# A change to a kernel

A Trainium2 kernel in Tile for eight cores. Each change is traced through the code before it is run; then its result is given, and at the end why.

## The reference

~~~python
import numpy as np
import jax
import jax.numpy as jnp
def _softmax(x, axis=-1):
    return jax.nn.softmax(x, axis=axis)
def _gelu(x):
    return jax.nn.gelu(x, approximate=True)
def _silu(x):
    return jax.nn.silu(x)
def _sigmoid(x):
    return jax.nn.sigmoid(x)
def _layernorm(x, axis=-1, eps=1e-05):
    m = jnp.mean(x, axis=axis, keepdims=True)
    v = jnp.var(x, axis=axis, keepdims=True)
    return (x - m) / jnp.sqrt(v + eps)
def _scatter_add(tgt, idx, src, axis=0):
    return tgt.at[idx].add(src)
def _segment_sum(src, seg, n):
    return jax.ops.segment_sum(src, seg, n)
kernel_name = 'mk_cond_resid_d1_seqx_r4_8652c8'
def setup_float32(seed: int=0):
    np.random.seed(seed)
    _w = jnp.asarray
    def _rec_inputs():
        import jax
        import jax.numpy as jnp
        _rk = jax.random.key(0)
        x = 0.0001044 + 1 * jax.random.normal(jax.random.fold_in(_rk, 1), (32, 256, 256), jnp.float32)
        _lenS = 256 - jax.random.randint(jax.random.fold_in(_rk, 7), (32,), 0, max(1, 256 // 4) + 1, jnp.int32)
        _lenS2 = 256 - jax.random.randint(jax.random.fold_in(_rk, 8), (32,), 0, max(1, 256 // 4) + 1, jnp.int32)
        cond_1024 = 0.00141218 + 0.997886 * jax.random.normal(jax.random.fold_in(_rk, 11), (32, 256), jnp.float32)
        return (x, cond_1024)
    x, cond_1024 = _rec_inputs()
    def _L0_cond_setup():
        import jax, jax.numpy as jnp
        import numpy as np
        B, T, C = (64, 128, 256)
        key = jax.random.key(0)
        ks = jax.random.split(key, 17)
        s_in = 1.0 / np.sqrt(C)
        def lin(kw, kb, fan_in):
            s = 1.0 / np.sqrt(fan_in)
            W = jax.random.uniform(kw, (C, fan_in), jnp.float32, -s, s)
            b = jax.random.uniform(kb, (C,), jnp.float32, -s, s)
            return (W, b)
        Wxz, bxz = lin(ks[0], ks[1], C)
        Whz, bhz = lin(ks[2], ks[3], C)
        Wxr, bxr = lin(ks[4], ks[5], C)
        Whr, bhr = lin(ks[6], ks[7], C)
        Wxh, bxh = lin(ks[8], ks[9], C)
        Whh, bhh = lin(ks[10], ks[11], C)
        Whq, bhq = lin(ks[12], ks[13], C)
        X = jax.random.normal(ks[14], (B, T, C), jnp.float32)
        h0 = jax.random.normal(ks[15], (B, C), jnp.float32)
        return {'X': X, 'h0': h0, 'Wxz': Wxz, 'bxz': bxz, 'Whz': Whz, 'bhz': bhz, 'Wxr': Wxr, 'bxr': bxr, 'Whr': Whr, 'bhr': bhr, 'Wxh': Wxh, 'bxh': bxh, 'Whh': Whh, 'bhh': bhh, 'Whq': Whq, 'bhq': bhq}
    _L0_cond_all = _L0_cond_setup()
    _L0_cond_in = {k: v for k, v in _L0_cond_all.items() if k in ('Wxz', 'bxz', 'Whz', 'bhz', 'Wxr', 'bxr', 'Whr', 'bhr', 'Wxh', 'bxh', 'Whh', 'bhh', 'Whq', 'bhq')}
    del _L0_cond_all
    return {'x': x, 'cond_1024': cond_1024, 'L0_cond_Wxz': _L0_cond_in['Wxz'], 'L0_cond_bxz': _L0_cond_in['bxz'], 'L0_cond_Whz': _L0_cond_in['Whz'], 'L0_cond_bhz': _L0_cond_in['bhz'], 'L0_cond_Wxr': _L0_cond_in['Wxr'], 'L0_cond_bxr': _L0_cond_in['bxr'], 'L0_cond_Whr': _L0_cond_in['Whr'], 'L0_cond_bhr': _L0_cond_in['bhr'], 'L0_cond_Wxh': _L0_cond_in['Wxh'], 'L0_cond_bxh': _L0_cond_in['bxh'], 'L0_cond_Whh': _L0_cond_in['Whh'], 'L0_cond_bhh': _L0_cond_in['bhh'], 'L0_cond_Whq': _L0_cond_in['Whq'], 'L0_cond_bhq': _L0_cond_in['bhq']}
def reference_float32(x, cond_1024, L0_cond_Wxz, L0_cond_bxz, L0_cond_Whz, L0_cond_bhz, L0_cond_Wxr, L0_cond_bxr, L0_cond_Whr, L0_cond_bhr, L0_cond_Wxh, L0_cond_bxh, L0_cond_Whh, L0_cond_bhh, L0_cond_Whq, L0_cond_bhq):
    import jax
    import jax.numpy as jnp
    def _L0_cond_ref(X, h0, Wxz, bxz, Whz, bhz, Wxr, bxr, Whr, bhr, Wxh, bxh, Whh, bhh, Whq, bhq):
        import jax, jax.numpy as jnp
        import numpy as np
        B, T, C = (64, 128, 256)
        Xz = jnp.einsum('btc,hc->tbh', X, Wxz) + bxz
        Xr = jnp.einsum('btc,hc->tbh', X, Wxr) + bxr
        Xh = jnp.einsum('btc,hc->tbh', X, Wxh) + bxh
        def step(H, xs):
            xz, xr, xh = xs
            Z = jax.nn.sigmoid(xz + H @ Whz.T + bhz)
            R = jax.nn.sigmoid(xr + H @ Whr.T + bhr)
            H_tilda = jnp.tanh(xh + R * H @ Whh.T + bhh)
            H_new = Z * H + (1.0 - Z) * H_tilda
            Y = H_new @ Whq.T + bhq
            return (H_new, Y)
        _, Ys = jax.lax.scan(step, h0, (Xz, Xr, Xh))
        return jnp.transpose(Ys, (1, 0, 2))
    x = x + _L0_cond_ref(x, cond_1024, L0_cond_Wxz, L0_cond_bxz, L0_cond_Whz, L0_cond_bhz, L0_cond_Wxr, L0_cond_bxr, L0_cond_Whr, L0_cond_bhr, L0_cond_Wxh, L0_cond_bxh, L0_cond_Whh, L0_cond_bhh, L0_cond_Whq, L0_cond_bhq)
    return x
_drawn_inputs = setup_float32
def setup_float32(seed=0):
    import zlib
    import numpy as np
    out = dict(_drawn_inputs(seed))
    spreads = {}
    factors = {'L0_cond_bxz': 21.65,
     'L0_cond_Whz': 3.845,
     'L0_cond_bhz': 23.279,
     'L0_cond_Wxr': 8.0,
     'L0_cond_bxr': 64.0,
     'L0_cond_Whr': 40.972,
     'L0_cond_bhr': 64.0,
     'L0_cond_bxh': 3.155,
     'L0_cond_bhh': 3.53}
    for name, (base, spread) in spreads.items():
        noise = np.random.default_rng([zlib.crc32(name.encode()), seed]).standard_normal(out[name].shape)
        drawn = base * np.exp(spread * noise) if base else spread * noise
        out[name] = jnp.asarray(drawn.astype(out[name].dtype))
    for name, factor in factors.items():
        out[name] = (out[name] * factor).astype(out[name].dtype)
    return out
def setup_inputs():
    return {k: jnp.asarray(v).astype(jnp.bfloat16) for k, v in setup_float32(0).items()}
def reference(**inputs):
    out = reference_float32(**{k: v.astype(jnp.float32) for k, v in inputs.items()})
    return jax.tree.map(lambda v: v.astype(jnp.bfloat16), out)
~~~

## The kernel

This version passes the check below.

~~~python
import contextlib
from concourse import mybir
from concourse.libnrt import CoreAddress, get_dma_mask_from_physical, logical_to_physical_core_id
from concourse.masks import make_identity
K_ITERS = 7
TOL = 3 * 2.0**-6
NB = 4
T = 256
TP = 258
P = 128
CORES = ("core_a", "core_b", "hbm")
def input_shard_spec():
    return {"x": (CORES, None, None), "cond_1024": (CORES, None)}
def kernel(tc, ins, outs):
    nc = tc.nc
    bf16, f32 = mybir.dt.bfloat16, mybir.dt.float32
    AF, ALU = mybir.ActivationFunctionType, mybir.AluOpType
    x, cond, out = ins["x"], ins["cond_1024"], outs[0]
    w = {g: ins["L0_cond_W" + g] for g in ("xz", "xr", "xh", "hz", "hr", "hh", "hq")}
    bias = {g: ins["L0_cond_b" + g] for g in ("xz", "hz", "xr", "hr", "xh", "hh", "hq")}
    with contextlib.ExitStack() as ctx:
        const = ctx.enter_context(tc.sbuf_pool(name="const", bufs=1))
        work = ctx.enter_context(tc.sbuf_pool(name="work", bufs=4))
        zpool = ctx.enter_context(tc.psum_pool(name="zpool", bufs=1))
        rpool = ctx.enter_context(tc.psum_pool(name="rpool", bufs=2))
        hpool = ctx.enter_context(tc.psum_pool(name="hpool", bufs=2))
        ident = const.tile([P, P], bf16, name="ident")
        ones = const.tile([P, T], bf16, name="ones")
        warm = const.tile([P, 1], f32, name="warm")
        wtile = const.tile([P, T], bf16, name="wtile")
        nc.vector.memset(wtile[:], 0.0)
        b2 = {g: const.tile([P, T], bf16, name="b2" + g) for g in "zhr"}
        for g in "zhr":
            nc.vector.memset(b2[g][:], 0.0)
        nc.vector.memset(warm[:], 0.0)
        nc.vector.memset(ones[:], 1.0)
        cond_sb = const.tile([NB, T], bf16, name="cond_sb")
        bq_sb = const.tile([P, T], bf16, name="bq_sb")
        nc.vector.memset(bq_sb[:], 0.0)
        make_identity(nc, ident[:])
        for g in "hr":
            for i in range(2):
                nc.gpsimd.dma_start(out=b2[g][i : i + 1, :], in_=bias["xh"[i] + g][None, :])
        x_sb = const.tile([P, NB, 2, T], bf16, name="x_sb")
        def load_x(b):
            nc.sync.dma_start(out=x_sb[:, b], in_=x[b].rearrange("(j p) c -> p j c", p=P))
        wT = {g: const.tile([P, 2, T], bf16, name="wT_" + g) for g in w}
        xT = [const.tile([P, 2, T], bf16, name=f"xT{b}") for b in range(NB)]
        nc.scalar.dma_start_transpose(out=wT["xz"][:], in_=w["xz"][:, :])
        for i in range(2):
            nc.scalar.dma_start(out=b2["z"][i : i + 1, :], in_=bias["xh"[i] + "z"][None, :])
        nc.scalar.dma_start(out=cond_sb[:], in_=cond[:, :])
        nc.scalar.activation(warm[:], warm[:], AF.Sigmoid)
        for dst, src in ((xT[0], x[0]), (wT["xh"], w["xh"]), (xT[1], x[1]), (wT["xr"], w["xr"]), (xT[2], x[2]),
                         (wT["hz"], w["hz"]), (wT["hh"], w["hh"]), (xT[3], x[3]), (wT["hr"], w["hr"]),
                         (wT["hq"], w["hq"])):
            nc.sync.dma_start_transpose(out=dst[:], in_=src[:, :])
        nc.sync.dma_start(out=bq_sb[0:1, :], in_=bias["hq"][None, :])
        for b in range(NB):
            load_x(b)
        Zt = [const.tile([P, 2, TP], f32, name=f"Zt{b}") for b in range(NB)]
        bt = [const.tile([P, 2, TP], f32, name=f"bt{b}") for b in range(NB)]
        Hb = [[const.tile([P, 2, TP], bf16, name=f"H{b}_{i}") for i in range(2)] for b in range(NB)]
        mine = [const.tile([P, 2 * T], bf16, name=f"mine{b}") for b in range(NB)]
        every = [const.tile([P, 7, 2 * T], bf16, name=f"every{b}") for b in range(NB)]
        bT = const.tile([P, 2, 1], f32, name="bT")
        btmp = const.tile([P, 2, 2], f32, name="btmp")
        xg = {}
        for b in range(NB):
            nc.vector.memset(Zt[b][:, :, 0 : TP : TP - 1], 0.0)
            nc.vector.memset(bt[b][:, :, TP - 1 : TP], 0.0)
        def zbank(b, dt=f32):
            return zpool.tile([P, 2, T], dt, name=f"pz{b}")
        def rbank(dt=f32, shape=(P, 2, T)):
            return rpool.tile(list(shape), dt, name="rbank")
        def hbank(dt=f32):
            return hpool.tile([P, 2, T], dt, name="hbank")
        def seed_z(batches):
            pb = rbank(bf16, (P, 2, 8))
            for k in range(2):
                nc.tensor.transpose(pb[:, k, 0:2], b2["z"][0:2, k * P : (k + 1) * P], ident[0:2, 0:2])
            nc.vector.tensor_copy(btmp[:], pb[:, :, 0:2])
            nc.vector.tensor_add(bT[:], btmp[:, :, 0:1], btmp[:, :, 1:2])
            for b in batches:
                nc.vector.tensor_copy(pz[b][:], bT[:].to_broadcast([P, 2, T]))
        def setup_h0():
            pc = rbank(bf16, (P, 2, 8))
            for k in range(2):
                nc.tensor.transpose(pc[:, k, 0:NB], cond_sb[:, k * P : (k + 1) * P], ident[0:NB, 0:NB])
            for b in range(NB):
                nc.vector.tensor_copy(bt[b][:, :, 0:1], pc[:, :, b : b + 1])
        def accumulate(ps, parts, fresh):
            for o in range(2):
                sl = slice(o * P, (o + 1) * P)
                for n, (lhsT, rhs) in enumerate(parts):
                    nc.tensor.matmul(ps[:, o, :], lhsT(sl), rhs(o), start=fresh and o == 0 and n == 0,
                                     stop=n == len(parts) - 1, skip_group_check=True)
        def proj(g, src):
            return [(lambda sl, k=k: wT[g][:, k, sl], lambda o, k=k: src[:, k, :]) for k in range(2)]
        def bias_rows(g):
            return [(lambda sl: b2[g][:, sl], lambda o: ones[:])]
        def xg_seed(g, b):
            return [(lambda sl: ident[:], lambda o: xg[g, b][:, o, :])]
        zcs, hts, Ds, Rs, RHs, phs = {}, {}, {}, {}, {}, {}
        def xz(b):
            if b:
                accumulate(pz[b], proj("xz", xT[b]), False)
            else:
                accumulate(pz[b], proj("xz", xT[b]) + bias_rows("z"), True)
            zact(b)
        def xh(b, eng):
            ph = hbank()
            accumulate(ph, proj("xh", xT[b]) + bias_rows("h"), True)
            tanh(b, ph)
            xg["h", b] = const.tile([P, 2, T], bf16, name=f"xg_h{b}")
            nc.scalar.copy(xg["h", b][:], ph[:])
            bmult(b, eng)
        def xr(b):
            ps = rbank()
            accumulate(ps, proj("xr", xT[b]) + bias_rows("r"), True)
            Rs[b] = work.tile([P, 2, T], bf16, name="R")
            nc.scalar.activation(Rs[b][:], ps[:], AF.Sigmoid)
            return ps
        def reset_keep(b, ps):
            reset(b, 1)
            xg["r", b] = const.tile([P, 2, T], bf16, name=f"xg_r{b}")
            nc.vector.tensor_copy(xg["r", b][:], ps[:])
        def zact(b, eng=None):
            zcs[b] = work.tile([P, 2, T], f32, name="zc")
            nc.scalar.activation(Zt[b][:, :, 1 : T + 1], pz[b][:], AF.Sigmoid)
            if eng is nc.scalar:
                nc.scalar.activation(zcs[b][:], pz[b][:], AF.Sigmoid, scale=-1.0)
            else:
                nc.gpsimd.tensor_scalar(zcs[b][:], Zt[b][:, :, 1 : T + 1], -1.0, 1.0, ALU.mult, ALU.add)
        def tanh(b, ph):
            hts[b] = work.tile([P, 2, T], f32, name="ht")
            nc.scalar.activation(hts[b][:], ph[:], AF.Tanh)
        def bmult(b, eng):
            eng.tensor_mul(bt[b][:, :, 1 : T + 1], zcs[b][:], hts[b][:])
        def scan(b, k):
            nc.vector.tensor_tensor_scan(Hb[b][k % 2][:].rearrange("p a t -> p (a t)"),
                                         Zt[b][:].rearrange("p a t -> p (a t)"),
                                         bt[b][:].rearrange("p a t -> p (a t)"),
                                         0.0, ALU.mult, ALU.add)
        def delta(b, k):
            Ds[b] = work.tile([P, 2, T], bf16, name="D")
            nc.vector.tensor_sub(Ds[b][:], Hb[b][k % 2][:, :, 0:T], Hb[b][(k - 1) % 2][:, :, 0:T])
        def gate_r(b, k):
            pr = rbank()
            accumulate(pr, xg_seed("r", b) + proj("hr", Hb[b][(k - 1) % 2][:, :, 0:T]), True)
            Rs[b] = work.tile([P, 2, T], bf16, name="R")
            nc.scalar.activation(Rs[b][:], pr[:], AF.Sigmoid)
        def reset(b, k):
            RHs[b] = work.tile([P, 2, T], bf16, name="RH")
            nc.vector.tensor_mul(RHs[b][:], Rs[b][:], Hb[b][(k - 1) % 2][:, :, 0:T])
        def stage_r(b, k):
            gate_r(b, k)
            reset(b, k)
        def stage_z(b, k, eng=None):
            accumulate(pz[b], proj("hz", Hb[b][0][:, :, 0:T] if k == 1 else Ds[b]), False)
            zact(b, eng)
        def seeded(i):
            return i % 4 != 3 and NB <= i < last
        def seed(b):
            phs[b] = hbank()
            nc.scalar.copy(phs[b][:], xg["h", b][:])
        def stage_h(b, i, eng=nc.gpsimd):
            if not seeded(i):
                phs[b] = hbank()
            accumulate(phs[b], ([] if seeded(i) else xg_seed("h", b)) + proj("hh", RHs[b]), not seeded(i))
            tanh(b, phs[b])
            bmult(b, eng)
        def finish(b):
            H = Hb[b][K_ITERS % 2]
            py = rbank()
            for j in range(2):
                nc.tensor.matmul(py[:, j, :], ident[:], x_sb[:, b, j, :], start=j == 0, stop=False, skip_group_check=True)
                nc.tensor.matmul(py[:, j, :], ones[:, 0:P], bq_sb[:], start=False, stop=False, skip_group_check=True)
            for j in range(2):
                for k in range(2):
                    nc.tensor.matmul(py[:, j, :], H[:, k, 1 + j * P : 1 + (j + 1) * P], wT["hq"][:, k, :],
                                     start=False, stop=k == 1, skip_group_check=True)
            nc.scalar.copy(mine[b][:].rearrange("p (j c) -> p j c", j=2), py[:])
        settled = const.tile([P, 1], f32, name="settled")
        agree = const.tile([P, 8, 1], f32, name="agree")
        moved = const.tile([P, NB], f32, name="moved")
        all_ones = const.tile([P, 1], f32, name="all_ones")
        nc.vector.memset(all_ones[:], 1.0)
        def measure(batches):
            for b in batches:
                D = work.tile([P, 2, T], bf16, name="D")
                nc.vector.tensor_sub(D[:], Hb[b][1][:, :, 1 : T + 1], Hb[b][0][:, :, 1 : T + 1])
                nc.vector.tensor_reduce(moved[:, b : b + 1], D[:], mybir.AxisListType.XY, ALU.max,
                                        apply_absolute_value=True)
        def verdict(flag):
            nc.vector.tensor_scalar(moved[:], moved[:], TOL, None, ALU.is_le)
            nc.vector.tensor_reduce(flag[:], moved[:], mybir.AxisListType.X, ALU.min)
        def unsettled(flag):
            count = rbank(f32, (1, 1))
            nc.tensor.matmul(count[:], flag[:], all_ones[:], start=True, stop=True)
            word = const.tile([1, 1], mybir.dt.int32, name="word")
            nc.vector.tensor_scalar(word[:], count[:], -1.0, float(P), ALU.mult, ALU.add)
            return nc.values_load(word[0:1, 0:1], min_val=0, max_val=P)
        pz = [zbank(b) for b in range(NB)]
        def warm_up(n):
            for i in range(n):
                nc.tensor.matmul(pz[i // 2 % NB][:, i % 2, :], wtile[:, 0:P], wtile[:], start=i % 2 == 0, stop=True,
                                 skip_group_check=True)
        warm_up(16)
        items = [(b, k) for k in range(1, K_ITERS + 1) for b in range(NB)]
        at = lambda i: items[i] if 0 <= i < len(items) else None
        act, dve, pool = nc.scalar, nc.vector, nc.gpsimd
        last = len(items) - NB
        with tc.manual_schedule(engines={mybir.EngineType.PE, mybir.EngineType.Activation,
                                         mybir.EngineType.DVE, mybir.EngineType.Pool}):
            seed_z(range(1, NB))
            xz(0)
            setup_h0()
            xh(0, dve)
            xz(1)
            xh(1, pool)
            scan(0, 0)
            pr = xr(0)
            reset_keep(0, pr)
            xz(2)
            xh(2, pool)
            scan(1, 0)
            pr = xr(1)
            reset_keep(1, pr)
            stage_z(0, 1)
            stage_h(0, 0)
            scan(2, 0)
            xz(3)
            xh(3, pool)
            pr = xr(2)
            stage_z(1, 1)
            scan(0, 1)
            reset_keep(2, pr)
            stage_h(1, 1)
            stage_z(2, 1)
            scan(3, 0)
            pr = xr(3)
            stage_h(2, 2)
            reset_keep(3, pr)
            delta(0, 1)
            scan(1, 1)
            stage_z(3, 1)
            for i in range(NB, last):
                stage_r(*at(i))
                stage_z(*at(i))
                stage_h(at(i - 1)[0], i - 1)
                if seeded(i):
                    seed(at(i)[0])
                if i == 14:
                    for e in every:
                        nc.gpsimd.memset(e[0:1, 0, 0:1], 0.0)
                if c := at(i - 3):
                    delta(*c)
                if c := at(i - 2):
                    scan(*c)
            K = K_ITERS
            stage_r(0, K)
            delta(1, K - 1)
            stage_z(0, K)
            stage_h(3, last - 1)
            scan(2, K - 1)
            stage_h(0, last, dve)
            stage_r(1, K)
            scan(0, K)
            stage_z(1, K)
            delta(2, K - 1)
            gate_r(2, K)
            stage_h(1, last + 1)
            finish(0)
            stage_z(2, K, act)
            scan(3, K - 1)
            reset(2, K)
            gate_r(3, K)
            scan(1, K)
            delta(3, K - 1)
            reset(3, K)
            stage_h(2, last + 2, dve)
            finish(1)
            stage_z(3, K, act)
            scan(2, K)
            stage_h(3, last + 3, dve)
            finish(2)
            scan(3, K)
            finish(3)
            measure(range(NB))
            verdict(settled)
        cc_stack = ctx.enter_context(contextlib.ExitStack())
        cc = cc_stack.enter_context(tc.collective(replica_groups=[list(range(8))], shared_outs=[e[:] for e in every] + [agree[:]], sems=NB + 1))
        for arm in tc.SwitchCoreId([mybir.EngineType.Pool, mybir.EngineType.SP]):
            rank = arm.logical % 8
            base = arm.logical - rank
            phys = [logical_to_physical_core_id(base + r, arm.node_id_4) for r in range(8)]
            masks = [get_dma_mask_from_physical(phys[r], phys[0]) for r in range(8)]
            if rank:
                for b in range(NB):
                    cc.remote_dma(every[b][:, rank - 1, :], mine[b][:], remote_sem=cc.sems[b],
                                  pid=CoreAddress.from_physical(phys[0]).pnc, routing_id=arm.pa.rid,
                                  dma_engine_mask=masks[rank])
                continue
            cc.wait_entry_barrier(synchronizes=[e[:] for e in every])
            for b in range(NB):
                nc.sync.dma_start(out=out[b].rearrange("(j p) c -> p j c", p=P),
                                  in_=mine[b][:].rearrange("p (j c) -> p j c", j=2))
                cc.wait_inc(cc.sems[b], sum(m.bit_count() for m in masks[1:]), acquire=[every[b][:]])
                for j in range(2):
                    nc.sync.dma_start(out=out[b + NB : 32 : NB, j * P : (j + 1) * P, :].rearrange("r p c -> p r c"),
                                      in_=every[b][:, :, j * T : (j + 1) * T])
        cc.remote_dma_broadcast_einops(agree[:], settled[:], remote_sem=cc.sems[NB], repeat="R p f -> S p R f")
        cc.wait_inc(cc.sems[NB], 16, acquire=[agree[:]])
        nc.vector.tensor_reduce(settled[:], agree[:].rearrange("p r f -> p (r f)"), mybir.AxisListType.X, ALU.min)
        cc_stack.close()
        def iterate():
            for b in range(NB):
                H = Hb[b][1][:, :, 0:T]
                accumulate(pz[b], proj("xz", xT[b]) + bias_rows("z") + proj("hz", H), True)
                stage_r(b, 0)
                zact(b)
                ph = hbank()
                accumulate(ph, xg_seed("h", b) + proj("hh", RHs[b]), True)
                tanh(b, ph)
                bmult(b, nc.gpsimd)
                nc.vector.tensor_copy(Hb[b][0][:], Hb[b][1][:])
                scan(b, 1)
        with tc.If(unsettled(settled) > 0):
            with tc.For_i(0, T // 8, 1):
                with tc.If(unsettled(settled) > 0):
                    with tc.For_i(0, 8, 1):
                        iterate()
                    measure(range(NB))
                    verdict(settled)
            for b in range(NB):
                finish(b)
            again = [const.tile([P, 8, 2 * T], bf16, name=f"again{b}") for b in range(NB)]
            with tc.collective(replica_groups=[list(range(8))], shared_outs=[a[:] for a in again], sems=NB) as cc:
                for b in range(NB):
                    cc.remote_dma_broadcast_einops(again[b][:], mine[b][:], remote_sem=cc.sems[b], repeat="R p f -> S p R f")
                for b in range(NB):
                    cc.wait_inc(cc.sems[b], 16, acquire=[again[b][:]])
                    for j in range(2):
                        nc.gpsimd.dma_start(out=out[b:32:NB, j * P : (j + 1) * P, :].rearrange("r p c -> p r c"),
                                          in_=again[b][:, :, j * T : (j + 1) * T])
~~~

## The check

Each version is built for the chip and then run in the instruction-level simulator with its race detector on. The run must end, and the outputs must be finite and agree with the reference within bounds. A version can fail by a data race, a semaphore race, a deadlock, NaN or inf, wrong values, a read of memory that it has not written, or a refusal by the build. The simulator fills memory that was never written with NaN and refuses most reads of bytes that still belong to an earlier tile. Tile gives a tile its slot at its first write; tiles of one tag take their slots in the order in which the code first writes them, while other ready work may be reordered; a deadlock over slots is found when the kernel is built.

## Change 1, to the kernel above

~~~diff
--- before.py
+++ after.py
@@ -37,7 +37,9 @@
         cond_sb = const.tile([NB, T], bf16, name="cond_sb")
         bq_sb = const.tile([P, T], bf16, name="bq_sb")
         nc.vector.memset(bq_sb[:], 0.0)
+        nc.gpsimd.dma_start(out=b2["z"][0:1, :], in_=bias["xz"][None, :])
         make_identity(nc, ident[:])
+        wn = const.tile([P, 2, T], bf16, name="wn")
         for g in "hr":
             for i in range(2):
                 nc.gpsimd.dma_start(out=b2[g][i : i + 1, :], in_=bias["xh"[i] + g][None, :])
@@ -46,9 +48,8 @@
             nc.sync.dma_start(out=x_sb[:, b], in_=x[b].rearrange("(j p) c -> p j c", p=P))
         wT = {g: const.tile([P, 2, T], bf16, name="wT_" + g) for g in w}
         xT = [const.tile([P, 2, T], bf16, name=f"xT{b}") for b in range(NB)]
-        nc.scalar.dma_start_transpose(out=wT["xz"][:], in_=w["xz"][:, :])
-        for i in range(2):
-            nc.scalar.dma_start(out=b2["z"][i : i + 1, :], in_=bias["xh"[i] + "z"][None, :])
+        nc.scalar.dma_start(out=wn[:], in_=w["xz"].rearrange("(o p) c -> p o c", p=P))
+        nc.scalar.dma_start(out=b2["z"][1:2, :], in_=bias["hz"][None, :])
         nc.scalar.dma_start(out=cond_sb[:], in_=cond[:, :])
         nc.scalar.activation(warm[:], warm[:], AF.Sigmoid)
         for dst, src in ((xT[0], x[0]), (wT["xh"], w["xh"]), (xT[1], x[1]), (wT["xr"], w["xr"]), (xT[2], x[2]),
@@ -75,6 +76,12 @@
             return rpool.tile(list(shape), dt, name="rbank")
         def hbank(dt=f32):
             return hpool.tile([P, 2, T], dt, name="hbank")
+        def transpose_xz():
+            ps = rbank(bf16)
+            for o in range(2):
+                for k in range(2):
+                    nc.tensor.transpose(ps[:, k, o * P : (o + 1) * P], wn[:, o, k * P : (k + 1) * P], ident[:])
+            nc.vector.tensor_copy(wT["xz"][:], ps[:])
         def seed_z(batches):
             pb = rbank(bf16, (P, 2, 8))
             for k in range(2):
@@ -206,13 +213,15 @@
             for i in range(n):
                 nc.tensor.matmul(pz[i // 2 % NB][:, i % 2, :], wtile[:, 0:P], wtile[:], start=i % 2 == 0, stop=True,
                                  skip_group_check=True)
-        warm_up(16)
+        warm_up(11)
         items = [(b, k) for k in range(1, K_ITERS + 1) for b in range(NB)]
         at = lambda i: items[i] if 0 <= i < len(items) else None
         act, dve, pool = nc.scalar, nc.vector, nc.gpsimd
         last = len(items) - NB
         with tc.manual_schedule(engines={mybir.EngineType.PE, mybir.EngineType.Activation,
                                          mybir.EngineType.DVE, mybir.EngineType.Pool}):
+            transpose_xz()
+            warm_up(2)
             seed_z(range(1, NB))
             xz(0)
             setup_h0()
~~~

### Trace

1. The hunks in order.
   - Hunk 1: the row `b2["z"][0:1, :]` is now loaded from `bias["xz"]` on the gpsimd queue before `make_identity`; a new const tile `wn` [128, 2, 256] bf16 is declared.
   - Hunk 2: the DMA transpose of `w["xz"]` on the scalar queue is removed, with the loop of two bias loads; added are a plain load of `wn` and a load of `b2["z"][1:2, :]` from `bias["hz"]`.
   - Hunk 3: `transpose_xz` is defined: one `rbank(bf16)` tile, four PE transposes, one VectorE copy into `wT["xz"]`.
   - Hunk 4: `warm_up(16)` becomes `warm_up(11)` outside the manual schedule; inside it `transpose_xz()` and `warm_up(2)` precede `seed_z`.

2. Bias rows. The old loop wrote row i from `bias["xh"[i] + "z"]`, so row 0 from `xz` and row 1 from `hz`. The new lines write the same rows from the same sources, each `[None, :]`, shape [1, 256] against [1, 256], bf16 to bf16. Both follow `nc.vector.memset(b2[g][:], 0.0)` in code, which covers all 128 rows. Two DMAs on different queues write disjoint partitions, and Tile tracks each against the memset. The readers, `b2["z"][0:2, ...]` in `seed_z` and `b2[g][:, sl]` in `bias_rows`, come later in code. Closed by the full-tile memset and tracked dependencies.

3. Load of `wn`. `w["xz"].rearrange("(o p) c -> p o c", p=P)` takes the [256, 256] weight to [128, 2, 256], so `wn[p, o, c] = W[o*128 + p, c]`. The partition is dim 0 on the SBUF side, later dims stay inside the row, and the last dim is contiguous, 512 bytes. That is a legal plain HWDGE load, 64 KiB in total. It writes all of `wn` before its first reader.

4. Does the transpose give the layout the removed DMA gave? The consumer is `proj`: lhsT `wT[g][:, k, sl]` with rhs `src[:, k, :]`, contracting over partitions. So `wT[p, k, h]` must be `W[h, k*128 + p]`; `xT` has c = k*128 + p likewise. For o=0, k=1 the input `wn[:, 0, 128:256]` has element [p, j] = W[p, 128 + j]. Its transpose is [j, p] = W[p, 128 + j], written to `ps[:, 1, 0:128]`, so `ps[j, 1, p] = W[p, 128 + j]`. That matches with h = p. For o=1, k=0: `ps[j, 0, 128 + p] = W[128 + p, j]`. It matches. The four blocks fill all 512 columns of each partition.

5. PSUM legality. The tile is bf16 [128, 2, 256], 1024 bytes a partition, inside one 2 KiB bank. Transposes write the input dtype uncast, and input and output are both bf16. The Trainium skill's PSUM page warns that a 2-byte transpose writes pairs as 4-byte words: here each output run is 128 elements, even, with unit step, starting at byte 0, 256, 512 or 768, all multiples of 4. Each element lands at its own address. It also says such a transpose clears the bank's bits and overwrites; nothing accumulates in this tile, so clearing between blocks loses nothing.

6. Operands of the transpose: in [128, 128], identity [128, 128] bf16, out [128, 128]. `ident` is written by `make_identity` outside the schedule and earlier in code. The VectorE copy reads PSUM bf16 and writes `wT["xz"]` in SBUF: one PSUM input, equal shapes [128, 2, 256]. Legal.

7. Is `wT["xz"]` written before its first read? The first read is `xz(0)`, after `transpose_xz()` in code. Is anything before it reading it, or does the sync queue's transpose list still name it? The list holds `xh`, `xr`, `hz`, `hh`, `hr`, `hq`; not `xz`. The sole writer is the copy. `iterate` reads it much later. All reads are ordered after the copy.

8. Slots of the `rbank` tag. `rpool` has bufs=2, one tag by `name="rbank"`. Banks: `zpool` 4, `rpool` 2, `hpool` 2, total 8; unchanged. First writers in order are now `transpose_xz` (slot 0), `seed_z` `pb` (slot 1), `setup_h0` `pc` (slot 0 again), `xr(0)` (slot 1), and so on.
   - `pc` needs slot 0 released: its last reader is the VectorE copy into `wT["xz"]`, before `seed_z`'s VectorE work in queue order.
   - `xr(0)` needs `pb` released: its reader is `tensor_copy(btmp, pb)`, earlier on VectorE.
   
   Each release depends only on earlier instructions. No cycle.

9. Cross-engine order in the manual schedule. PE: four transposes, 4 warm-up... `warm_up(2)` issues i = 0, 1, that is two matmuls, not four; the count is corrected here. Then two transposes of `b2["z"]`, then `xz(0)`. VectorE: copy `wT["xz"]`, then `btmp`, `bT`, three seeds. The first waits on PE transposes, which wait on the `wn` DMA and the Pool identity, both emitted before. Pool's DMA issue of the `xz` bias waits on the VectorE memset of `b2["z"]`, outside and earlier. The scalar queue's DMAs are issued before the warm activation. All waits point backward.

10. Warm-up counts and the `has_written` bits: the hazard is here, since `accumulate(pz[b], ..., False)` for b = 1..3 relies on bits set by warm-up so that the matmul adds to VectorE's seed. The Trainium skill's PSUM page says VectorE writes do not set bits, and a matmul without `first_mm` overwrites where the bit is clear. `warm_up(16)`: `pz[i // 2 % 4]`, half `i % 2`; i = 0..7 covers four banks both halves, 8..15 again. `warm_up(11)`: i = 0..7 covers all four banks, both halves. i = 8, 9: `pz[0]` again, both halves. i = 10: 10 // 2 % 4 = 1, half 0, with `start=i % 2 == 0`, which is True. This `first_mm` clears the bits of all of `pz[1]`'s bank on the four quadrants (128 output columns of `wtile[:, 0:P]`) and then sets only columns 0..255. Half 1, columns 256..511, is left with bits clear; i = 11, which set them, is not issued.

11. Does something set `pz[1]` half 1 again before `xz(1)`? `warm_up(2)` inside the schedule has i = 0, 1: both `pz[0]`. `transpose_xz` and `seed_z` transposes write `rbank` banks. `seed_z` writes `pz[1]` from VectorE by `nc.vector.tensor_copy(pz[b][:], ...)`, which sets no bit. `xz(0)` writes `pz[0]` only. So at `xz(1)`, `accumulate(pz[1], proj("xz", xT[1]), False)` with `fresh` False gives `start=False` everywhere. For o=0 bits are set: seed + products. For o=1, n=0 the bits are clear: the first matmul overwrites the seed, sets the bits; n=1 adds.

12. Consequence. `pz[1][:, 1, :]` lacks `bxz + bhz` for output channels 128..255. Later `stage_z(1, k)` only adds `hz` contributions or deltas, so the bias never returns. The scales are `'L0_cond_bxz': 21.65` and `'L0_cond_bhz': 23.279` on uniform draws within 1/16, so each bias spans about ±1.35 and ±1.45. Z for one batch in four, half its channels, moves by tenths, changing H and Y by far more than bf16 rounding. Does the fallback repair it? `measure` tests only whether iterates agree within `TOL`; a wrong fixed point settles just as well. If it were unsettled, `iterate` would use `bias_rows("z")` with `True`, but `tc.If(unsettled(settled) > 0)` would need the residual above `TOL`, and missing bias does not create that for a recurrence still contracting through Z gates. Batches b of every core land in `out`, so the error reaches the output.

13. The others: `pz[2]` and `pz[3]` keep both halves' bits from i = 4..7; `pz[0]` starts fresh in `xz(0)`. Memory is written everywhere, since VectorE seeded `pz[1]`; no NaN arises, and the overwritten values are finite.

14. Weighing. The moved loads, the PE transpose, the slots and the ordering all close. The odd warm-up count leaves `pz[1]`'s second half with clear bits on every schedule that keeps PE in code order, and the simulator follows those bits. The forecast is finite but wrong values in batch 1 of each core.

Verdict before the run: it gives wrong values (chance of passing: 6 in 100).

### Result

The version gave wrong values.

~~~text
AssertionError: relative error 2.405696e-02 > 2e-2
assert 0.024056959510874314 < 0.02
~~~

## Trying a fix

Step 10 already found this fault. The message reports relative error 2.405696e-02 against the bound 2e-2: finite but wrong, as a bias missing from `pz[1][:, 1, :]` gives. `warm_up(11)` ends on the even i = 10, whose start leaves that half's bits clear. The repair must end each count on a whole bank.

~~~diff
--- before.py
+++ after.py
@@ -214,5 +214,5 @@
                 nc.tensor.matmul(pz[i // 2 % NB][:, i % 2, :], wtile[:, 0:P], wtile[:], start=i % 2 == 0, stop=True,
                                  skip_group_check=True)
-        warm_up(11)
+        warm_up(12)
         items = [(b, k) for k in range(1, K_ITERS + 1) for b in range(NB)]
         at = lambda i: items[i] if 0 <= i < len(items) else None
~~~

With 12, i = 11 writes `pz[1]` half 1 with start False and sets its bits after i = 10 cleared them. The banks of `pz[2]` and `pz[3]` keep their bits from i = 4..7, and `warm_up(2)` covers both halves of `pz[0]`, which `xz(0)` starts afresh. So all three seeds are added to. No tile, slot or space changes. The remaining risk is a second fault behind the wrong values, in the PE transpose or the bias loads, whose layouts check out. Chance of passing: 93 in 100.

The patched version passed the check.

The pass confirms that the twelfth warm-up trip restores the bits that the seed of `pz[1]` needs; the patched version was not run on a chip. It does not show how large each missing bias was. The try's "must end each count on a whole bank" is stricter than needed: a count that ends on half of `pz[0]`, such as 9, would do no harm, since `xz(0)` starts that bank afresh; only the seeded banks need both halves' bits. The patch cures the fault and keeps the whole change but for the count, at the price of one more matmul. Starting `xz` afresh with `bias_rows("z")` for every batch would also mend it, but would give up the VectorE seeds.

## Why change 1 failed

The rule is on the Trainium skill's PSUM page: a start clears the written bits of the whole 2 KiB bank on the quadrants written, the matmul sets only its own columns, and a VectorE write sets none. A later matmul without a start then overwrites the seed where the bit is clear. Before the change, `warm_up(16)` ran trip 11 after trip 10. A chip would be harmed too: the page measured this clearing on silicon.

The trace in hindsight. The forecast was right. Step 10 decided it by running `warm_up(11)` to its last trip, and step 11 closed the escape through `warm_up(2)` and `seed_z`.

Step 3 is false where it says "64 KiB in total": `wn` holds 128 × 2 × 256 × 2 bytes, which is 128 KiB; nothing rested on it.

Step 12's size of the error ("by far more than bf16 rounding") and its claim that the fallback would not engage were estimates; the result shows an error only just past the bound. The message does not say which branch ran, but `iterate` rebuilds `pz[b]` with `bias_rows("z")` and would have put the bias back, so wrong values fit a fallback that did not run.

The patched version keeps `transpose_xz`, the moved bias loads and the extra `rbank` tile, so its pass settles the doubts of steps 2 to 9 for the simulator.

To carry over. When the count of warm-up matmuls that also prepare written bits is changed, run the loop to its last trip and check that every half of every bank seeded by VectorE still has its bits set, since a start on one half clears the whole bank's.
